# A change to a kernel

A Trainium2 kernel in Tile for eight cores. Each change is traced through the code before it is run; then its result is given, and at the end why.

## The inputs

From the reference program:

~~~python
kernel_name = 'mk_xattn_ffn_d1_seqx_r4_693b3c'
~~~

The reference program's inputs, by name, type and shape, before any split over the cores:

~~~text
x: bfloat16 [8, 512, 256]
ctx_1024: bfloat16 [8, 512, 256]
L0_xattn_Wq: bfloat16 [256, 256]
L0_xattn_Wkv: bfloat16 [256, 512]
L0_xattn_Wout: bfloat16 [256, 256]
L0_xattn_bout: bfloat16 [256]
L0_ffn_q_node_w: bfloat16 [15, 256]
L0_ffn_q_node_b: bfloat16 [15]
L0_ffn_q_w1: bfloat16 [16, 256, 64]
L0_ffn_q_b1: bfloat16 [16, 64]
L0_ffn_q_w2: bfloat16 [16, 64, 256]
L0_ffn_q_b2: bfloat16 [16, 256]
L0_ffn_k_node_w: bfloat16 [15, 256]
L0_ffn_k_node_b: bfloat16 [15]
L0_ffn_k_w1: bfloat16 [16, 256, 64]
L0_ffn_k_b1: bfloat16 [16, 64]
L0_ffn_k_w2: bfloat16 [16, 64, 256]
L0_ffn_k_b2: bfloat16 [16, 256]
L0_ffn_v_node_w: bfloat16 [15, 256]
L0_ffn_v_node_b: bfloat16 [15]
L0_ffn_v_w1: bfloat16 [16, 256, 64]
L0_ffn_v_b1: bfloat16 [16, 64]
L0_ffn_v_w2: bfloat16 [16, 64, 256]
L0_ffn_v_b2: bfloat16 [16, 256]
~~~

## The kernel

This version passes the check below.

~~~python
import numpy as np
import ml_dtypes
from contextlib import ExitStack
from concourse import mybir
import concourse.bass as bass
from concourse.libnrt import CoreAddress
from concourse.replica_groups import get_dma_mask_from_physical, logical_to_physical_core_id
F32 = mybir.dt.float32
BF = mybir.dt.bfloat16
FP = mybir.dt.float16
I32 = mybir.dt.int32
A = mybir.ActivationFunctionType
O = mybir.AluOpType
AX = mybir.AxisListType
PSUM = bass.MemoryType.PSUM
SHIFT = 8.0
DEN_MIN = 2.0 ** -8
DEN_MAX = 60000.0
BIG = float(2.0 ** 100)
TREES = ("q", "k", "v")
ORDER = (1, 0, 2)
def input_shard_spec():
    m = ("core_a", "core_b", "hbm")
    return {"x": (m, None, None), "ctx_1024": (m, None, None)}
def _tree_tables():
    mask = np.zeros((48, 3, 8, 128), np.float32)
    sel = np.zeros((48, 48), np.float32)
    for leaf in range(16):
        cur, col = 0, np.zeros(16, np.float32)
        for lev in range(4):
            bit = (leaf >> (3 - lev)) & 1
            col[cur] = 1.0 if bit else -1.0
            col[15] -= 1.0 if bit else 0.0
            cur = 2 * cur + 1 + bit
        for t in range(3):
            c, half = leaf // 2, leaf % 2
            mask[t * 16:t * 16 + 16, t, c, half * 64:half * 64 + 64] = BIG * col[:, None]
            col3 = col.copy()
            col3[15] += 1.0
            sel[t * 16:t * 16 + 16, t * 16 + leaf] = col3
    return mask.reshape(48, -1), sel
def kernel(tc, ins, outs):
    nc = tc.nc
    bf = ml_dtypes.bfloat16
    mask_np, sel_np = _tree_tables()
    idn = np.zeros((128, 129), np.float32)
    idn[:, 0:128] = np.eye(128)
    idn[:, 128] = -1.0 * (np.arange(128) // 16 % 2 == 1)
    mask_d = nc.inline_tensor(mask_np.astype(bf), name="masktab")
    sel_d = nc.inline_tensor(sel_np.astype(bf), name="seltab")
    idn_d = nc.inline_tensor(idn, name="idn")
    idb_d = nc.inline_tensor(np.eye(128, dtype=bf), name="idb")
    idf_d = nc.inline_tensor(np.eye(128, dtype=np.float16), name="idf")
    with ExitStack() as es:
        es.enter_context(tc.manual_schedule())
        W = es.enter_context(tc.tile_pool(name="w", bufs=1))
        D = es.enter_context(tc.tile_pool(name="d", bufs=1))
        T = es.enter_context(tc.tile_pool(name="t", bufs=2))
        PP = es.enter_context(tc.tile_pool(name="pp", bufs=4))
        psO = es.enter_context(tc.tile_pool(name="psO", bufs=1, space=PSUM))
        psM = es.enter_context(tc.tile_pool(name="psM", bufs=3, space=PSUM))
        psSx = ExitStack()
        psS = psSx.enter_context(tc.tile_pool(name="psS", bufs=1, space=PSUM))
        x = D.tile([128, 4, 256], BF, name="x")
        ctx = D.tile([128, 4, 256], BF, name="ctx")
        idb = W.tile([128, 128], BF, name="idb")
        idf = W.tile([128, 128], FP, name="idf")
        ident = W.tile([128, 129], F32, name="ident")
        wq = W.tile([128, 2, 256], BF, name="wq")
        wkv = W.tile([128, 2, 512], BF, name="wkv")
        wo = W.tile([128, 2, 256], BF, name="wo")
        bo = W.tile([128, 256], BF, name="bo")
        nwt = W.tile([48, 256], BF, name="nwt")
        nb = W.tile([48, 1], BF, name="nb")
        b1r = W.tile([24, 128], BF, name="b1r")
        b2 = W.tile([128, 3, 256], BF, name="b2")
        w1s = W.tile([128, 3, 16, 2, 64], BF, name="w1s")
        w1 = W.tile([128, 3, 2, 16, 64], BF, name="w1")
        w2 = W.tile([128, 3, 8, 256], BF, name="w2")
        mask = W.tile([128, 3, 8, 128], BF, name="mask")
        selw = W.tile([128, 48], BF, name="selw")
        wqd = W.tile([128, 2, 16, 2, 16], BF, name="wqd")
        wkd = W.tile([128, 2, 16, 2, 16], BF, name="wkd")
        V = D.tile([128, 8, 16, 17], FP, name="V")
        gT = D.tile([128, 4, 128], FP, name="gT")
        selT = D.tile([128, 4, 128], FP, name="selT")
        warm = W.tile([128, 512], BF, name="warm")
        epsc = W.tile([128, 1], F32, name="epsc")
        onec = W.tile([128, 1], F32, name="onec")
        mhalf = W.tile([128, 4], F32, name="mhalf")
        nc.gpsimd.memset(warm[:], 0.0)
        nc.gpsimd.memset(nwt[:], 0.0)
        nc.gpsimd.memset(nb[:], 1.0)
        xr = ins["x"][0].rearrange("(t p) d -> p t d", p=128)
        nc.sync.dma_start(out=x[:, 0], in_=xr[:, 0])
        nc.scalar.dma_start(out=idb[:], in_=idb_d[:, :])
        nc.sync.dma_start(out=ctx[:], in_=ins["ctx_1024"][0].rearrange("(t p) d -> p t d", p=128))
        nc.scalar.dma_start(out=ident[:], in_=idn_d[:, :])
        nc.sync.dma_start(out=wkv[:], in_=ins["L0_xattn_Wkv"][:, :].rearrange("(p k) n -> p k n", k=2))
        nc.sync.dma_start(out=wq[:], in_=ins["L0_xattn_Wq"][:, :].rearrange("(p k) n -> p k n", k=2))
        nc.sync.dma_start(out=x[:, 1:4], in_=xr[:, 1:4])
        nc.sync.dma_start(out=wo[:], in_=ins["L0_xattn_Wout"][:, :].rearrange("(p k) n -> p k n", k=2))
        nc.sync.dma_start(out=bo[:], in_=ins["L0_xattn_bout"][:].rearrange("(a n) -> a n", a=1).to_broadcast([128, 256]))
        nc.vector.memset(epsc[:], 1e-5)
        nc.vector.memset(mhalf[:], -0.5)
        nc.vector.memset(onec[:], 1.0)
        nc.scalar.preload_act_table_set("natural_log_exp_and_others")
        nc.gpsimd.memset(V[:, :, :, 16:17], 1.0)
        nc.gpsimd.memset(b2[:].bitcast(I32), 0.0)
        nc.gpsimd.memset(selw[:].bitcast(I32), 0.0)
        nc.vector.memset(gT[:].bitcast(I32), 0.0)
        nc.vector.memset(selT[:].bitcast(I32), 0.0)
        nc.gpsimd.memset(mask[:].bitcast(I32), 0.0)
        for t, n in enumerate(TREES):
            nc.sync.dma_start(out=nwt[t * 16:t * 16 + 15, :], in_=ins[f"L0_ffn_{n}_node_w"][:, :])
            nc.sync.dma_start(out=b1r[t * 8:t * 8 + 8, :], in_=ins[f"L0_ffn_{n}_b1"][:, :].rearrange("(c l) h -> c (l h)", l=2))
            with nc.allow_non_contiguous_dma(reason="small bias vectors"):
                nc.sync.dma_start(out=nb[t * 16:t * 16 + 15, :], in_=ins[f"L0_ffn_{n}_node_b"][:].rearrange("(n a) -> n a", a=1))
            nc.sync.dma_start(out=b2[t * 16:t * 16 + 16, t, :], in_=ins[f"L0_ffn_{n}_b2"][:, :])
        nc.sync.dma_start(out=selw[0:48, :], in_=sel_d[:, :])
        nc.sync.dma_start(out=mask[0:48], in_=mask_d[:, :].rearrange("p (t c j) -> p t c j", t=3, c=8))
        for t in ORDER:
            n = TREES[t]
            nc.sync.dma_start(out=w1s[:, t], in_=ins[f"L0_ffn_{n}_w1"][:, :, :].rearrange("l (p k) h -> p l k h", k=2))
            nc.sync.dma_start(out=w2[:, t], in_=ins[f"L0_ffn_{n}_w2"][:, :, :].rearrange("(c l) h o -> (l h) c o", l=2))
        nc.sync.dma_start(out=idf[:], in_=idf_d[:, :])
        pw = psO.tile([128, 512], F32, name="po")
        def keep_warm(n, cols=512):
            for _ in range(n):
                nc.tensor.matmul(pw[:, 0:cols], warm[:, 0:128], warm[:, 0:cols], start=True, stop=True)
        keep_warm(7)
        xnT = D.tile([128, 2, 512], FP, name="xnT")
        xnL = D.tile([128, 2, 512], FP, name="xnL")
        ctxT = D.tile([128, 2, 512], BF, name="ctxT")
        qx = D.tile([128, 4, 512], FP, name="qx")
        kT = D.tile([128, 4, 1024], FP, name="kT")
        nwT = W.tile([128, 2, 48], BF, name="nwT")
        st = D.tile([128, 4, 6], F32, name="st")
        mv = D.tile([128, 4, 2], F32, name="mv")
        lv = D.tile([128, 4], F32, name="lv")
        rs = D.tile([128, 4], F32, name="rs")
        xf = D.tile([128, 4, 256], F32, name="xf")
        xb = D.tile([128, 4, 256], F32, name="xb")
        b1f = W.tile([128, 24], F32, name="b1f")
        nbneg = W.tile([48, 1], F32, name="nbneg")
        wk4 = wkv[:, :, 0:256].rearrange("p k (h d) -> p k h d", h=16)
        wq4 = wq[:].rearrange("p k (h d) -> p k h d", h=16)
        wkg = [[wkd[:, k, 4 * g:4 * g + 4].rearrange("p h u d -> p (h u d)") for k in range(2)] for g in range(4)]
        wqg = [[wqd[:, k, 4 * g:4 * g + 4].rearrange("p h u d -> p (h u d)") for k in range(2)] for g in range(4)]
        def x_stats(t):
            nc.vector.bn_stats(st[:, t, :], x[:, t, :])
        def x_norm(ts):
            for t in ts:
                nc.vector.bn_aggr(mv[:, t, :], st[:, t, :])
            c = slice(ts[0], ts[-1] + 1)
            if ts[0] > 0:
                nc.gpsimd.tensor_scalar(lv[:, c], mv[:, c, 1], 1e-5, 0.0, op0=O.add, op1=O.add)
                nc.gpsimd.tensor_tensor(rs[:, c], lv[:, c], mhalf[:, 0:len(ts)], op=O.pow)
                return
            nc.scalar.activation(lv[:, c], mv[:, c, 1], A.Ln, bias=epsc[:])
            nc.scalar.activation(rs[:, c], lv[:, c], A.Exp, scale=-0.5)
        def x_scale(ts):
            for t in ts:
                nc.vector.tensor_scalar(xf[:, t, :], x[:, t, :], mv[:, t, 0:1], rs[:, t:t + 1], op0=O.subtract, op1=O.mult)
        def copy(eng, out, in_):
            if eng == "act":
                nc.scalar.copy(out, in_)
            else:
                nc.vector.tensor_copy(out, in_)
        def ctx_t(t):
            pt = psM.tile([128, 2, 128], BF, name="pm")
            for k in range(2):
                nc.tensor.transpose(pt[:, k, :], ctx[:, t, k::2], idb[:])
            nc.scalar.copy(ctxT[:, :, t * 128:t * 128 + 128], pt[:])
        def ctx_k(g, eng):
            pk = psM.tile([128, 512], F32, name="pm")
            for k in range(2):
                nc.tensor.matmul(pk[:], wkg[g][k], ctxT[:, k, :], start=(k == 0), stop=(k == 1))
            copy(eng, kT[:, g, 0:512], pk[:])
        def proj_v(kbs, eng):
            ps = psM.tile([128, len(kbs), 256], F32, name="pm")
            for i, kb in enumerate(kbs):
                src = ctxT if kb < 4 else xnT
                c0 = (kb % 4) * 128
                for k in range(2):
                    nc.tensor.matmul(ps[:, i], src[:, k, c0:c0 + 128], wkv[:, k, 256:512], start=(k == 0), stop=(k == 1))
            copy(eng, V[:, kbs[0]:kbs[-1] + 1, :, 0:16], ps[:].rearrange("p k (h d) -> p k h d", h=16))
        def x_t(t, eng):
            c = slice(t * 128, t * 128 + 128)
            pt = psM.tile([128, 2, 128], F32, name="pm")
            for k in range(2):
                nc.tensor.transpose(pt[:, k, :], xf[:, t, k::2], ident[:, 0:128])
            copy(eng, xnT[:, :, c], pt[:])
            nc.vector.tensor_tensor(xnL[:, :, c], pt[:], xnT[:, :, c], op=O.subtract)
        def proj_q(t, g0, ng, eng):
            c = slice(t * 128, t * 128 + 128)
            ps = psM.tile([128, ng, 128], F32, name="pm")
            for g in range(ng):
                for i, (k, src) in enumerate(((0, xnT), (1, xnT), (0, xnL), (1, xnL))):
                    nc.tensor.matmul(ps[:, g, :], wqg[g0 + g][k], src[:, k, c], start=(i == 0), stop=(i == 3))
            qh = T.tile([128, ng, 128], FP, name="qh")
            copy(eng, qh[:], ps[:])
            nc.vector.scalar_tensor_tensor(qx[:, g0:g0 + ng, c], qh[:], ident[:, 128:129], ps[:], op0=O.mult, op1=O.add)
        def proj_k(t, eng):
            c = slice(t * 128, t * 128 + 128)
            pk = psM.tile([128, 4, 128], F32, name="pm")
            for g in range(4):
                for k in range(2):
                    nc.tensor.matmul(pk[:, g, :], wkg[g][k], xnT[:, k, c], start=(k == 0), stop=(k == 1))
            copy(eng, kT[:, :, 512 + t * 128:640 + t * 128], pk[:])
        def small_weights():
            ptn = psM.tile([128, 2, 48], BF, name="pm")
            for k in range(2):
                nc.tensor.transpose(ptn[:, k, :], nwt[:, k::2], idb[0:48, 0:48])
            nc.vector.tensor_copy(nwT[:], ptn[:])
            ptb = psM.tile([128, 24], BF, name="pm")
            nc.tensor.transpose(ptb[:], b1r[:], idb[0:24, 0:24])
            nc.vector.tensor_copy(b1f[:], ptb[:])
            nc.vector.tensor_scalar(nbneg[:], nb[:], -1.0, None, op0=O.mult)
        x_stats(0)
        x_norm([0])
        x_scale([0])
        for u in range(2):
            for k in range(2):
                nc.vector.tensor_copy(wkd[:, k, :, u, :], wk4[:, k])
        for u in range(2):
            for k in range(2):
                nc.vector.tensor_copy(wqd[:, k, :, u, :], wq4[:, k])
        for t in range(4):
            ctx_t(t)
            if t == 1:
                x_t(0, "act")
        keep_warm(2)
        ctx_k(0, "act")
        keep_warm(1)
        x_stats(1)
        x_stats(2)
        proj_q(0, 0, 2, "act")
        x_stats(3)
        proj_q(0, 2, 2, "act")
        x_norm([1, 2, 3])
        x1 = D.tile([128, 4, 256], F32, name="x1")
        q2T = D.tile([128, 2, 512], FP, name="q2T")
        k2T = D.tile([128, 2, 512], FP, name="k2T")
        v2 = D.tile([128, 4, 256], FP, name="v2")
        every = [D.tile([128, 8, 256], BF, name=f"every{t}") for t in range(4)]
        for t in range(4):
            nc.gpsimd.tensor_add(xb[:, t], x[:, t], bo[:])
        for e in every:
            nc.gpsimd.memset(e[:].bitcast(I32), 0.0)
        class Fill:
            pass
        def s_fill(t, units):
            f = Fill()
            f.units = units
            s = psS.tile([128, 4, 4, 128], F32, name="s")
            for u, (g, kb) in enumerate(units):
                for j in range(4):
                    r = 32 * j
                    nc.tensor.matmul(s[:, j, u, :], kT[r:r + 32, g, kb * 128:kb * 128 + 128],
                                     qx[r:r + 32, g, t * 128:t * 128 + 128], start=True, stop=True,
                                     skip_group_check=True)
            f.P = PP.tile([128, 4, 4, 128], FP, name="P")
            nc.scalar.activation(f.P[:], s[:], A.Exp, bias=-SHIFT, scale=0.25)
            if units[0][1] == 4 + t:
                for j in range(4):
                    nc.gpsimd.affine_select(f.P[:, j], f.P[:, j], pattern=[[0, 4], [1, 128]],
                                            compare_op=O.is_ge, fill=0.0, base=0, channel_multiplier=-1)
            return f
        def av(po, f, first):
            for u, (g, kb) in enumerate(f.units):
                for j in range(4):
                    h = 4 * g + j
                    nc.tensor.matmul(po[:, h, :], f.P[:, j, u, :], V[:, kb, h, :], start=(first and u + j == 0), stop=True,
                                     skip_group_check=True)
        stream = []
        for t in range(4):
            if t == 0:
                fills = [[(g, kb) for kb in range(4)] for g in range(4)]
                fills.insert(2, [(g, 4) for g in range(4)])
            else:
                fills = [[(g, kb) for g in range(4)] for kb in range(4 + t)]
                fills.insert(len(fills) - 2, [(g, 4 + t) for g in range(4)])
            for i, units in enumerate(fills):
                stream.append((t, units, i == len(fills) - 3, i == len(fills) - 1))
        tail = [0]
        xTall = D.tile([128, 4, 2, 2, 128], FP, name="xTall")
        dens = D.tile([128, 4, 16], F32, name="dens")
        flag = W.tile([1, 1], I32, name="flag")
        cnt = W.tile([128, 1], F32, name="cnt")
        cnts = W.tile([1, 8, 16], F32, name="cnts")
        mine = W.tile([1, 16], F32, name="mine")
        nc.gpsimd.memset(mine[:], 0.0)
        nc.gpsimd.memset(cnts[:], 0.0)
        def guard():
            ok = W.tile([128, 64], F32, name="ok")
            df = dens[:].rearrange("p t h -> p (t h)")
            nc.vector.tensor_scalar(ok[:], df, DEN_MIN, None, op0=O.is_ge)
            nc.vector.scalar_tensor_tensor(ok[:], df, DEN_MAX, ok[:], op0=O.is_le, op1=O.mult)
            nc.vector.tensor_reduce(cnt[:], ok[:], axis=AX.X, op=O.add)
        def guard_flag():
            pc = psM.tile([1, 1], F32, name="pm")
            nc.tensor.matmul(pc[:], cnt[:], onec[:], start=True, stop=True)
            nc.vector.tensor_copy(mine[0:1, 0:1], pc[:])
        def chain(t, po, check=True):
            yield 0.0, 0.84, 0.0
            rd = T.tile([128, 16], F32, name="rd")
            nc.vector.tensor_scalar(dens[:, t], po[:, :, 16], DEN_MIN / 2, None, op0=O.max)
            nc.vector.reciprocal(rd[:], dens[:, t])
            o = T.tile([128, 16, 16], F32, name="o")
            nc.vector.tensor_tensor(o[:], po[:, :, 0:16], rd[:].unsqueeze(2).to_broadcast([128, 16, 16]), op=O.mult)
            yield 0.43, 0.8, 0.0
            pt = psM.tile([128, 2, 128], F32, name="pm")
            of = o[:].rearrange("p h d -> p (h d)")
            for k in range(2):
                nc.tensor.transpose(pt[:, k, :], of[:, k::2], ident[:, 0:128])
            oT = T.tile([128, 2, 2, 128], FP, name="oT")
            nc.vector.tensor_copy(oT[:, 0], pt[:])
            nc.vector.tensor_tensor(oT[:, 1], pt[:], oT[:, 0], op=O.subtract)
            yield 0.43, 1.2, 0.68
            ps = psM.tile([128, 256], F32, name="pm")
            for i in range(2):
                for k in range(2):
                    nc.tensor.matmul(ps[:], oT[:, i, k, :], wo[:, k, :], start=(i + k == 0), stop=(i + k == 2))
            nc.vector.tensor_tensor(x1[:, t, :], ps[:], xb[:, t, :], op=O.add)
            st2 = T.tile([128, 6], F32, name="st2")
            mv2 = T.tile([128, 2], F32, name="mv2")
            rs2 = T.tile([128, 1], F32, name="rs2")
            nc.vector.bn_stats(st2[:], x1[:, t, :])
            nc.vector.bn_aggr(mv2[:], st2[:])
            nc.vector.tensor_scalar(rs2[:], mv2[:, 1:2], 1e-5, None, op0=O.add)
            nc.gpsimd.tensor_tensor(rs2[:], rs2[:], mhalf[:, 0:1], op=O.pow)
            yield 0.0, 0.33, 0.0
            xn2 = T.tile([128, 256], F32, name="xn2")
            nc.vector.tensor_scalar(xn2[:], x1[:, t, :], mv2[:, 0:1], rs2[:], op0=O.subtract, op1=O.mult)
            yield 0.43, 0.8, 0.0
            pt = psM.tile([128, 2, 128], F32, name="pm")
            for k in range(2):
                nc.tensor.transpose(pt[:, k, :], xn2[:, k::2], ident[:, 0:128])
            xT = xTall[:, t]
            nc.vector.tensor_copy(xT[:, 0], pt[:])
            nc.vector.tensor_tensor(xT[:, 1], pt[:], xT[:, 0], op=O.subtract)
            yield 0.22, 0.26, 0.0
            ps = psM.tile([48, 128], F32, name="pm")
            for i in range(2):
                for k in range(2):
                    nc.tensor.matmul(ps[:], nwT[:, k, :], xT[:, i, k, :], start=(i + k == 0), stop=(i + k == 2))
            nc.vector.tensor_scalar(gT[0:48, t, :], ps[:], nbneg[:], None, op0=O.is_ge)
            yield 0.06, 0.2, 0.0
            ps = psM.tile([48, 128], F32, name="pm")
            nc.tensor.matmul(ps[:], selw[:], gT[:, t, :], start=True, stop=True)
            nc.vector.tensor_scalar(selT[0:48, t, :], ps[:], 0.0, None, op0=O.max)
            if t == 3 and check:
                guard()
        def ffn(t, order):
            tok = slice(t * 128, t * 128 + 128)
            xT = xTall[:, t]
            hids = {}
            def l1(tr):
                hid = T.tile([128, 8, 128], FP, name="hid", bufs=3)
                hids[tr] = hid
                for g in range(2):
                    for i in range(4):
                        yield 0.165, (0.95 if i == 3 else 0.0), i == 0
                        if i == 0:
                            ph = psM.tile([128, 4, 128], F32, name="pm")
                        c = 4 * g + i
                        nc.tensor.matmul(ph[:, i, :], mask[:, tr, c, :], gT[:, t, :], start=True, stop=False)
                        for k in range(2):
                            nc.tensor.matmul(ph[:, i, :], w1[:, tr, k, 2 * c:2 * c + 2, :].rearrange("p l h -> p (l h)"),
                                             xT[:, 0, k, :], start=False, stop=(k == 1))
                    if tail[0] == 2 or (tail[0] == 1 and g == 1):
                        for i in range(4):
                            c = 4 * g + i
                            nc.scalar.activation(hid[:, c, :], ph[:, i, :], A.Relu, bias=b1f[:, 8 * tr + c:8 * tr + c + 1])
                    else:
                        hb = T.tile([128, 4, 128], FP, name="hb")
                        nc.vector.scalar_tensor_tensor(hb[:], ph[:], -30000.0,
                                                       b1f[:, 8 * tr + 4 * g:8 * tr + 4 * g + 4].unsqueeze(2).to_broadcast([128, 4, 128]),
                                                       op0=O.max, op1=O.add)
                        nc.vector.tensor_scalar(hid[:, 4 * g:4 * g + 4, :], hb[:], 0.0, None, op0=O.max)
            def l2(tr):
                hid = hids[tr]
                for half in range(2):
                    yield 0.48, (0.35 if half else 0.0), half == 0
                    if tr < 2:
                        if half == 0:
                            pq = psM.tile([128, 2, 128], F32, name="pm")
                        nc.tensor.matmul(pq[:, half, :], b2[:, tr, half * 128:half * 128 + 128], selT[:, t, :], start=True, stop=False)
                        for c in range(8):
                            nc.tensor.matmul(pq[:, half, :], w2[:, tr, c, half * 128:half * 128 + 128], hid[:, c, :],
                                             start=False, stop=(c == 7))
                    else:
                        if half == 0:
                            pq = psM.tile([128, 256], F32, name="pm")
                            nc.tensor.matmul(pq[:], selT[:, t, :], b2[:, 2, :], start=True, stop=False)
                        for c in range(4 * half, 4 * half + 4):
                            nc.tensor.matmul(pq[:], hid[:, c, :], w2[:, 2, c, :], start=False, stop=(c == 7))
                if tr < 2:
                    nc.vector.tensor_copy((q2T if tr == 0 else k2T)[:, :, tok], pq[:])
                else:
                    nc.vector.tensor_copy(v2[:, t, :], pq[:])
            a, b, c = order
            yield from l1(a)
            yield from l1(b)
            yield from l2(a)
            if t == 3:
                yield from l2(b)
                yield from l1(c)
            else:
                yield from l1(c)
                yield from l2(b)
            yield from l2(c)
        heavy = []
        chains = []
        class Steps:
            def __init__(self, gen):
                self.gen = gen
                self.cost = next(gen)
            def emit(self):
                self.cost = next(self.gen, None)
            def some(self, n):
                for _ in range(n):
                    self.emit()
        class Clock:
            now = dve = act = exp_end = chain_at = 0.0
            evicted = [0.0] * 3
            def heavy_start(self, step):
                return max(self.now, self.evicted[-3] + 0.06) if step.cost[2] else self.now
            def pick(self, slot):
                for step in heavy:
                    if gate.get(step, 0) <= slot:
                        return step
                return None
            def heavy(self, step):
                pe, dve, alloc = step.cost[0:3]
                self.now = self.heavy_start(step) + pe
                if dve < 0:
                    self.act = max(self.act, self.exp_end, self.now + 0.1) - dve
                    self.evicted.append(self.act)
                elif dve > 0:
                    self.dve = max(self.dve, self.now + 0.1) + dve
                    self.evicted.append(self.dve)
                step.emit()
                if step.cost is None:
                    heavy.remove(step)
            def chain(self):
                step = chains[0]
                pe, dve, post = step.cost
                self.now = max(self.now, self.chain_at if pe else 0.0)
                if pe:
                    self.now = max(self.now, self.evicted[-3] + 0.06) + pe
                self.dve = max(self.dve, self.now + 0.1, self.chain_at) + dve
                if pe:
                    self.evicted.append(self.dve)
                self.chain_at = self.dve + post + 0.08
                step.emit()
                if step.cost is None:
                    chains.pop(0)
        clk, gate = Clock(), {}
        def early0():
            yield 0.43, 0.35, True
            ctx_k(1, "dve")
            yield 0.43, 0.7, True
            proj_k(0, "dve")
            x_scale([1])
            yield 0.43, -0.5, True
            ctx_k(2, "act")
            yield 0.43, 0.35, True
            proj_v([0, 1], "dve")
            yield 0.43, -0.5, True
            proj_v([2, 3], "act")
        def early1():
            yield 0.43, 0.8, True
            x_t(1, "dve")
            yield 0.43, -0.5, True
            ctx_k(3, "act")
        def early2():
            yield 0.22, 0.7, True
            proj_v([4], "dve")
            x_scale([2])
            yield 0.43, 0.83, True
            proj_q(1, 0, 2, "dve")
        def early3():
            yield 0.43, 1.2, True
            proj_q(1, 2, 2, "dve")
            x_scale([3])
        def single(pe, dve, fn, *args):
            yield pe, dve, True
            fn(*args)
        plan = [(0, early0()), (1, early1()), (2, early2()), (3, early3()),
                (4, single(0.43, -0.5, proj_k, 1, "act")), (4, single(0.43, 0.8, x_t, 2, "dve")),
                (5, single(0.22, 0.3, proj_v, [5], "dve")),
                (5, single(0.43, 0.83, proj_q, 2, 0, 2, "dve")), (6, single(0.43, 0.83, proj_q, 2, 2, 2, "dve")),
                (6, single(0.1, 0.3, small_weights)),
                (7, single(0.43, -0.5, proj_k, 2, "act")), (8, single(0.43, 0.8, x_t, 3, "dve")),
                (8, single(0.22, 0.3, proj_v, [6], "dve")),
                (9, single(0.43, 0.83, proj_q, 3, 0, 2, "dve")),
                (9, single(0.43, 0.83, proj_q, 3, 2, 2, "dve")),
                (10, single(0.43, -0.5, proj_k, 3, "act")),
                (10, single(0.22, 0.3, proj_v, [7], "dve"))]
        for slot, gen in plan:
            heavy.append(Steps(gen))
            gate[heavy[-1]] = slot
        held, ready, po = [], [], {}
        def do_av(item):
            t, f, last = item
            first = t not in po
            if first:
                po[t] = psO.tile([128, 16, 17], F32, name="po")
            av(po[t], f, first)
            if last:
                chains.append(Steps(chained(t)))
                clk.chain_at = clk.now
        def chained(t):
            yield from chain(t, po[t])
            heavy.append(Steps(ffn(t, ORDER)))
        for i, (t, units, is_diag, is_last) in enumerate(stream):
            f = s_fill(t, units)
            clk.now = max(clk.now, clk.exp_end + 0.08) + 0.42
            clk.exp_end = max(clk.now + 0.08, clk.act) + 1.76 + (0.3 if i == 0 else 0.0)
            avs = ready
            ready = [(t, f, is_last)]
            if is_diag:
                held, ready = [(t, f, False)], []
            elif is_last:
                avs, held = avs + held, []
            for item in avs:
                had = len(chains)
                do_av(item)
                clk.now += 0.5
                if len(chains) > had == 0:
                    clk.chain()
            if i == 0:
                for _ in range(5):
                    clk.heavy(heavy[0])
            limit = clk.exp_end - 0.02
            while clk.now < limit:
                if chains and (chains[0].cost[0] == 0 or clk.chain_at <= clk.now):
                    if clk.now + chains[0].cost[0] <= limit + 0.1:
                        clk.chain()
                        continue
                step = clk.pick(i)
                if step is not None and clk.heavy_start(step) + step.cost[0] <= limit + 0.1:
                    clk.heavy(step)
                elif chains and clk.chain_at + chains[0].cost[0] <= limit:
                    clk.chain()
                else:
                    n = int((limit - clk.now) / 0.3)
                    if n > 0:
                        pd = psM.tile([128, 512], F32, name="pm")
                        for _ in range(n):
                            nc.tensor.matmul(pd[:], warm[:, 0:128], warm[:], start=True, stop=True)
                    break
            if i in (1, 4, 7):
                tt = ORDER[i // 3]
                nc.gpsimd.tensor_copy(w1[:, tt].bitcast(I32).rearrange("p k l h -> p l k h"), w1s[:, tt].bitcast(I32))
        for item in ready:
            do_av(item)
            clk.now += 0.55
        psSx.close()
        psT = es.enter_context(tc.tile_pool(name="psT", bufs=4, space=PSUM))
        res = [D.tile([128, 256], BF, name=f"res{t}") for t in range(4)]
        mx = [D.tile([128, 2], F32, name=f"mx{t}") for t in range(4)]
        nm = [D.tile([128, 1], F32, name=f"nm{t}") for t in range(4)]
        sm = [D.tile([128, 1], F32, name=f"sm{t}") for t in range(4)]
        rc = [D.tile([128, 1], F32, name=f"rc{t}") for t in range(4)]
        p2 = [D.tile([128, 512], FP, name=f"p2{t}") for t in range(4)]
        pT = [D.tile([128, 4, 128], FP, name=f"pT{t}") for t in range(4)]
        s2, pa = [None] * 4, [None] * 4
        def scores2(t, c0, c1, reduce=True):
            if s2[t] is None:
                s2[t] = psT.tile([128, 512], F32, name="s2")
            for oc in range(2):
                nc.tensor.matmul(s2[t][:, c0:c1], q2T[:, oc, t * 128:t * 128 + 128], k2T[:, oc, c0:c1],
                                 start=(oc == 0), stop=(oc == 1))
            if reduce:
                reduce2(t, c0, c1)
        def reduce2(t, c0, c1):
            i = 0 if c0 == 0 else 1
            nc.vector.tensor_reduce(mx[t][:, i:i + 1], s2[t][:, c0:c1], axis=AX.X, op=O.max)
        def negmax2(t, split=True):
            if split and t < 3:
                nc.vector.tensor_scalar(nm[t][:], mx[t][:, 0:1], mx[t][:, 1:2], -1.0 / 16, op0=O.max, op1=O.mult)
            else:
                nc.vector.tensor_scalar(nm[t][:], mx[t][:, 0:1], -1.0 / 16, None, op0=O.mult)
        def exp2(t):
            nc.scalar.activation(p2[t][:], s2[t][:], A.Exp, bias=nm[t][:], scale=1.0 / 16, accum_out=sm[t][:])
        def finish2(t):
            nc.vector.scalar_tensor_tensor(res[t][:], pa[t][:], rc[t][:], x1[:, t, :], op0=O.mult, op1=O.add)
        def transpose2(t, eng):
            pt = psM.tile([128, 4, 128], FP, name="pm")
            for kb in range(4):
                nc.tensor.transpose(pt[:, kb, :], p2[t][:, kb * 128:kb * 128 + 128], idf[:])
            copy(eng, pT[t][:], pt[:])
        def av2(t, kbs):
            if pa[t] is None:
                pa[t] = psT.tile([128, 256], F32, name="s2")
            for kb in kbs:
                nc.tensor.matmul(pa[t][:], pT[t][:, kb, :], v2[:, kb, :], start=(kb == 0), stop=(kb == 3))
        def scores2_early():
            for t in range(3):
                yield 0.32, 0.47, True
                scores2(t, 0, 384)
        comm = ExitStack()
        heavy.append(Steps(scores2_early()))
        tail[0] = 2
        while chains:
            step = clk.pick(99)
            if chains[0].cost[0] and clk.now < clk.chain_at and step is not None:
                clk.heavy(step)
            else:
                clk.chain()
        last = heavy.pop()
        while heavy:
            clk.heavy(heavy[0])
        tail[0] = 1
        steps = last.some
        cc = comm.enter_context(tc.collective(replica_groups=[list(range(8))],
                                              shared_outs=[cnts[:]] + [e[:] for e in every], sems=5))
        steps(8)
        guard_flag()
        inc = cc.remote_dma_broadcast_einops(cnts[:], mine[:], remote_sem=cc.sems[4], repeat="R p f -> S p R f")
        cc.wait_inc(cc.sems[4], inc, acquire=[cnts[:]])
        steps(8)
        steps(4)
        steps(2)
        for t in range(2):
            scores2(t, 384, 512)
        for t in range(2):
            negmax2(t)
        exp2(0)
        exp2(1)
        steps(6)
        transpose2(0, "dve")
        scores2(2, 384, 512)
        negmax2(2)
        scores2(3, 0, 512)
        negmax2(3)
        transpose2(1, "dve")
        exp2(2)
        exp2(3)
        av2(0, range(3))
        steps(1)
        steps(1)
        av2(1, range(3))
        transpose2(2, "act")
        for t in range(4):
            nc.vector.reciprocal(rc[t][:], sm[t][:])
        av2(0, [3])
        finish2(0)
        av2(1, [3])
        finish2(1)
        transpose2(3, "act")
        av2(2, range(4))
        finish2(2)
        av2(3, range(4))
        finish2(3)
        safe = W.tile([1, 1], F32, name="safe")
        nc.vector.tensor_reduce(safe[:], cnts[:, :, 0], axis=AX.X, op=O.add)
        nc.vector.tensor_scalar(flag[:], safe[:], 8 * 8192 - 0.5, None, op0=O.is_lt)
        def store(t):
            eng = nc.sync if t % 2 == 0 else nc.scalar
            eng.dma_start(out=outs[0][:, t * 128:t * 128 + 128, :].rearrange("r p f -> p r f"), in_=every[t][:])
        for arm in tc.SwitchCoreId([mybir.EngineType.Pool], n=128):
            rank = arm.logical % 8
            chip = [logical_to_physical_core_id(arm.logical - rank + r, arm.node_id_4) for r in range(8)]
            masks = [get_dma_mask_from_physical(c, chip[0]) for c in chip]
            root = CoreAddress.from_physical(chip[0])
            for t in range(4):
                cc.remote_dma(every[t][:, rank, :], res[t][:], remote_sem=cc.sems[t], pid=root.pnc,
                              routing_id=root.rid, dma_engine_mask=masks[rank])
                if rank == 0:
                    cc.wait_inc(cc.sems[t], sum(m.bit_count() for m in masks), acquire=[every[t][:]])
        comm.close()
        for t in range(4):
            store(t)
        unsafe = nc.values_load(flag[0:1, 0:1], min_val=0, max_val=1)
        with tc.If(unsafe != 0, preferred_fallthrough_block=True, label="exact"):
            for t in range(4):
                nkb = 5 + t
                negm = T.tile([128, 128], F32, name="negm")
                nc.vector.memset(negm[:], 0.0)
                for h in range(16):
                    g, r = h // 4, 32 * (h % 4)
                    lq = qx[r:r + 32, g, t * 128:t * 128 + 128]
                    hm = T.tile([128, 3], F32, name="hm")
                    nk = (nkb - 1) * 128
                    parts = [(0, 512)] + ([(512, nk)] if nk > 512 else [])
                    for i, (c0, c1) in enumerate(parts):
                        sq = psT.tile([128, 512], F32, name="s2")
                        nc.tensor.matmul(sq[:, 0:c1 - c0], lq, kT[r:r + 32, g, c0:c1], start=True, stop=True)
                        nc.vector.tensor_reduce(hm[:, i:i + 1], sq[:, 0:c1 - c0], axis=AX.X, op=O.max)
                    sq = psT.tile([128, 128], F32, name="s2")
                    nc.tensor.matmul(sq[:], lq, kT[r:r + 32, g, nk:nk + 128], start=True, stop=True)
                    sd = T.tile([128, 128], F32, name="sd")
                    nc.vector.tensor_copy(sd[:], sq[:])
                    nc.gpsimd.affine_select(sd[:], sd[:], pattern=[[-1, 128]], compare_op=O.is_ge, fill=-3.0e38,
                                            base=0, channel_multiplier=1)
                    n = len(parts)
                    nc.vector.tensor_reduce(hm[:, n:n + 1], sd[:], axis=AX.X, op=O.max)
                    nc.vector.tensor_reduce(negm[:, h:h + 1], hm[:, 0:n + 1], axis=AX.X, op=O.max, negate=True)
                pt = psM.tile([128, 128], F32, name="pm")
                nc.tensor.transpose(pt[:], negm[:], ident[:, 0:128])
                nmT = T.tile([128, 128], F32, name="nmT")
                nc.vector.tensor_copy(nmT[:], pt[:])
                po = psO.tile([128, 16, 17], F32, name="po")
                for h in range(16):
                    g, r = h // 4, 32 * (h % 4)
                    for b0 in range(0, nkb, 4):
                        nb_ = min(4, nkb - b0)
                        sT = psT.tile([128, 4, 128], F32, name="s2")
                        for b in range(nb_):
                            kb = b0 + b
                            nc.tensor.matmul(sT[:, b, :], ident[:, h:h + 1].to_broadcast([128, 128]), nmT[:],
                                             start=(b == 0), stop=False, skip_group_check=True)
                        for b in range(nb_):
                            kb = b0 + b
                            nc.tensor.matmul(sT[:, b, :], kT[r:r + 32, g, kb * 128:kb * 128 + 128],
                                             qx[r:r + 32, g, t * 128:t * 128 + 128], start=False, stop=True,
                                             skip_group_check=True)
                        P = PP.tile([128, 4, 128], FP, name="P")
                        nc.scalar.activation(P[:, 0:nb_], sT[:, 0:nb_], A.Exp, scale=0.25)
                        if b0 + nb_ == nkb:
                            nc.gpsimd.affine_select(P[:, nb_ - 1], P[:, nb_ - 1], pattern=[[1, 128]],
                                                    compare_op=O.is_ge, fill=0.0, base=0, channel_multiplier=-1)
                        for b in range(nb_):
                            nc.tensor.matmul(po[:, h, :], P[:, b, :], V[:, b0 + b, h, :], start=(h + b0 + b == 0), stop=True,
                                             skip_group_check=True)
                for _ in chain(t, po, False):
                    pass
                for _ in ffn(t, ORDER):
                    pass
            for t in range(4):
                s2[t], pa[t] = None, None
            for t in range(4):
                scores2(t, 0, 512)
                negmax2(t, False)
                exp2(t)
                transpose2(t, "dve")
                nc.vector.reciprocal(rc[t][:], sm[t][:])
            for t in range(4):
                av2(t, range(4))
                finish2(t)
            with tc.collective(replica_groups=[list(range(8))], shared_outs=[e[:] for e in every], sems=4) as cc:
                for t in range(4):
                    inc = cc.remote_dma_broadcast_einops(every[t][:], res[t][:], remote_sem=cc.sems[t],
                                                         repeat="R p f -> S p R f")
                for t in range(4):
                    cc.wait_inc(cc.sems[t], inc, acquire=[every[t][:]])
            for t in range(4):
                store(t)
~~~

## The check

Each version is built for the chip and then run in the instruction-level simulator with its race detector on. The run must end, and the outputs must be finite and agree with the reference within bounds. A version can fail by a data race, a semaphore race, a deadlock, NaN or inf, wrong values, a read of memory that it has not written, or a refusal by the build. The simulator fills memory that was never written with NaN and refuses most reads of bytes that still belong to an earlier tile. Tile gives a tile its slot at its first write; tiles of one tag take their slots in the order in which the code first writes them, while other ready work may be reordered; a deadlock over slots is found when the kernel is built.

## Change 1, to the kernel above

~~~diff
--- before.py
+++ after.py
@@ -209,10 +209,12 @@
                     nc.tensor.matmul(pk[:, g, :], wkg[g][k], xnT[:, k, c], start=(k == 0), stop=(k == 1))
             copy(eng, kT[:, :, 512 + t * 128:640 + t * 128], pk[:])
         def small_weights():
+            yield 0.1, 0.15, True
             ptn = psM.tile([128, 2, 48], BF, name="pm")
             for k in range(2):
                 nc.tensor.transpose(ptn[:, k, :], nwt[:, k::2], idb[0:48, 0:48])
             nc.vector.tensor_copy(nwT[:], ptn[:])
+            yield 0.05, 0.25, True
             ptb = psM.tile([128, 24], BF, name="pm")
             nc.tensor.transpose(ptb[:], b1r[:], idb[0:24, 0:24])
             nc.vector.tensor_copy(b1f[:], ptb[:])
@@ -309,7 +311,7 @@
             nc.vector.reciprocal(rd[:], dens[:, t])
             o = T.tile([128, 16, 16], F32, name="o")
             nc.vector.tensor_tensor(o[:], po[:, :, 0:16], rd[:].unsqueeze(2).to_broadcast([128, 16, 16]), op=O.mult)
-            yield 0.43, 0.8, 0.0
+            yield 0.37, 0.8, 0.0
             pt = psM.tile([128, 2, 128], F32, name="pm")
             of = o[:].rearrange("p h d -> p (h d)")
             for k in range(2):
@@ -317,7 +319,7 @@
             oT = T.tile([128, 2, 2, 128], FP, name="oT")
             nc.vector.tensor_copy(oT[:, 0], pt[:])
             nc.vector.tensor_tensor(oT[:, 1], pt[:], oT[:, 0], op=O.subtract)
-            yield 0.43, 1.2, 0.68
+            yield 0.4, 1.2, 0.68
             ps = psM.tile([128, 256], F32, name="pm")
             for i in range(2):
                 for k in range(2):
@@ -333,14 +335,14 @@
             yield 0.0, 0.33, 0.0
             xn2 = T.tile([128, 256], F32, name="xn2")
             nc.vector.tensor_scalar(xn2[:], x1[:, t, :], mv2[:, 0:1], rs2[:], op0=O.subtract, op1=O.mult)
-            yield 0.43, 0.8, 0.0
+            yield 0.37, 0.8, 0.0
             pt = psM.tile([128, 2, 128], F32, name="pm")
             for k in range(2):
                 nc.tensor.transpose(pt[:, k, :], xn2[:, k::2], ident[:, 0:128])
             xT = xTall[:, t]
             nc.vector.tensor_copy(xT[:, 0], pt[:])
             nc.vector.tensor_tensor(xT[:, 1], pt[:], xT[:, 0], op=O.subtract)
-            yield 0.22, 0.26, 0.0
+            yield 0.28, 0.26, 0.0
             ps = psM.tile([48, 128], F32, name="pm")
             for i in range(2):
                 for k in range(2):
@@ -361,7 +363,7 @@
                 hids[tr] = hid
                 for g in range(2):
                     for i in range(4):
-                        yield 0.165, (0.95 if i == 3 else 0.0), i == 0
+                        yield 0.2, (0.0 if i < 3 else -1.0 if tail[0] else 0.95), i == 0
                         if i == 0:
                             ph = psM.tile([128, 4, 128], F32, name="pm")
                         c = 4 * g + i
@@ -382,7 +384,7 @@
             def l2(tr):
                 hid = hids[tr]
                 for half in range(2):
-                    yield 0.48, (0.35 if half else 0.0), half == 0
+                    yield 0.59, (0.35 if half else 0.0), half == 0
                     if tr < 2:
                         if half == 0:
                             pq = psM.tile([128, 2, 128], F32, name="pm")
@@ -440,7 +442,7 @@
                     self.evicted.append(self.act)
                 elif dve > 0:
                     self.dve = max(self.dve, self.now + 0.1) + dve
-                    self.evicted.append(self.dve)
+                    self.evicted.append(self.dve - (0.28 if dve == 0.95 else 0.0))
                 step.emit()
                 if step.cost is None:
                     heavy.remove(step)
@@ -459,46 +461,46 @@
                     chains.pop(0)
         clk, gate = Clock(), {}
         def early0():
-            yield 0.43, 0.35, True
+            yield 0.53, 0.35, True
             ctx_k(1, "dve")
-            yield 0.43, 0.7, True
+            yield 0.53, 0.7, True
             proj_k(0, "dve")
             x_scale([1])
-            yield 0.43, -0.5, True
+            yield 0.53, -0.5, True
             ctx_k(2, "act")
-            yield 0.43, 0.35, True
+            yield 0.53, 0.35, True
             proj_v([0, 1], "dve")
-            yield 0.43, -0.5, True
+            yield 0.53, -0.5, True
             proj_v([2, 3], "act")
         def early1():
-            yield 0.43, 0.8, True
+            yield 0.37, 0.8, True
             x_t(1, "dve")
-            yield 0.43, -0.5, True
+            yield 0.53, -0.5, True
             ctx_k(3, "act")
         def early2():
-            yield 0.22, 0.7, True
+            yield 0.27, 0.7, True
             proj_v([4], "dve")
             x_scale([2])
-            yield 0.43, 0.83, True
+            yield 0.53, 0.83, True
             proj_q(1, 0, 2, "dve")
         def early3():
-            yield 0.43, 1.2, True
+            yield 0.53, 1.2, True
             proj_q(1, 2, 2, "dve")
             x_scale([3])
         def single(pe, dve, fn, *args):
             yield pe, dve, True
             fn(*args)
         plan = [(0, early0()), (1, early1()), (2, early2()), (3, early3()),
-                (4, single(0.43, -0.5, proj_k, 1, "act")), (4, single(0.43, 0.8, x_t, 2, "dve")),
-                (5, single(0.22, 0.3, proj_v, [5], "dve")),
-                (5, single(0.43, 0.83, proj_q, 2, 0, 2, "dve")), (6, single(0.43, 0.83, proj_q, 2, 2, 2, "dve")),
-                (6, single(0.1, 0.3, small_weights)),
-                (7, single(0.43, -0.5, proj_k, 2, "act")), (8, single(0.43, 0.8, x_t, 3, "dve")),
-                (8, single(0.22, 0.3, proj_v, [6], "dve")),
-                (9, single(0.43, 0.83, proj_q, 3, 0, 2, "dve")),
-                (9, single(0.43, 0.83, proj_q, 3, 2, 2, "dve")),
-                (10, single(0.43, -0.5, proj_k, 3, "act")),
-                (10, single(0.22, 0.3, proj_v, [7], "dve"))]
+                (4, single(0.53, -0.5, proj_k, 1, "act")), (4, single(0.37, 0.8, x_t, 2, "dve")),
+                (5, single(0.27, 0.3, proj_v, [5], "dve")),
+                (5, single(0.53, 0.83, proj_q, 2, 0, 2, "dve")), (6, single(0.53, 0.83, proj_q, 2, 2, 2, "dve")),
+                (7, small_weights()),
+                (7, single(0.53, -0.5, proj_k, 2, "act")), (8, single(0.37, 0.8, x_t, 3, "dve")),
+                (8, single(0.27, 0.3, proj_v, [6], "dve")),
+                (9, single(0.53, 0.83, proj_q, 3, 0, 2, "dve")),
+                (9, single(0.53, 0.83, proj_q, 3, 2, 2, "dve")),
+                (10, single(0.53, -0.5, proj_k, 3, "act")),
+                (10, single(0.27, 0.3, proj_v, [7], "dve"))]
         for slot, gen in plan:
             heavy.append(Steps(gen))
             gate[heavy[-1]] = slot
@@ -536,14 +538,14 @@
                     clk.heavy(heavy[0])
             limit = clk.exp_end - 0.02
             while clk.now < limit:
-                if chains and (chains[0].cost[0] == 0 or clk.chain_at <= clk.now):
+                if chains and clk.chain_at <= max(clk.now, clk.dve):
                     if clk.now + chains[0].cost[0] <= limit + 0.1:
                         clk.chain()
                         continue
                 step = clk.pick(i)
                 if step is not None and clk.heavy_start(step) + step.cost[0] <= limit + 0.1:
                     clk.heavy(step)
-                elif chains and clk.chain_at + chains[0].cost[0] <= limit:
+                elif chains and (chains[0].cost[0] == 0 or clk.chain_at + chains[0].cost[0] <= limit):
                     clk.chain()
                 else:
                     n = int((limit - clk.now) / 0.3)
@@ -600,14 +602,14 @@
                 nc.tensor.matmul(pa[t][:], pT[t][:, kb, :], v2[:, kb, :], start=(kb == 0), stop=(kb == 3))
         def scores2_early():
             for t in range(3):
-                yield 0.32, 0.47, True
-                scores2(t, 0, 384)
+                yield 0.4, 0.0, False
+                scores2(t, 0, 384, False)
         comm = ExitStack()
         heavy.append(Steps(scores2_early()))
         tail[0] = 2
         while chains:
             step = clk.pick(99)
-            if chains[0].cost[0] and clk.now < clk.chain_at and step is not None:
+            if clk.now + 0.1 < clk.chain_at and step is not None:
                 clk.heavy(step)
             else:
                 clk.chain()
@@ -623,6 +625,8 @@
         inc = cc.remote_dma_broadcast_einops(cnts[:], mine[:], remote_sem=cc.sems[4], repeat="R p f -> S p R f")
         cc.wait_inc(cc.sems[4], inc, acquire=[cnts[:]])
         steps(8)
+        for t in range(3):
+            reduce2(t, 0, 384)
         steps(4)
         steps(2)
         for t in range(2):
@@ -640,16 +644,14 @@
         transpose2(1, "dve")
         exp2(2)
         exp2(3)
+        steps(2)
         av2(0, range(3))
-        steps(1)
-        steps(1)
-        av2(1, range(3))
-        transpose2(2, "act")
         for t in range(4):
             nc.vector.reciprocal(rc[t][:], sm[t][:])
         av2(0, [3])
         finish2(0)
-        av2(1, [3])
+        transpose2(2, "act")
+        av2(1, range(4))
         finish2(1)
         transpose2(3, "act")
         av2(2, range(4))
~~~

### Trace

1. The diff, in order.
- `small_weights` becomes a two-step generator: step one writes `nwT`, step two writes `b1f` and `nbneg`. Each allocates one `psM` tile, tag `pm` (3 slots).
- Yield costs in `chain`, `l1`, `l2`, `early0`..`early3` and `plan` change; only the build-time `Clock` reads them.
- `Clock.heavy` records evictions 0.28 earlier when `dve == 0.95`.
- `plan`: `small_weights` moves from gate 6 to gate 7.
- The stream loop tests `clk.chain_at <= max(clk.now, clk.dve)`, and its `elif` admits zero-PE chain steps.
- `scores2_early` drops its reductions; `reduce2(t, 0, 384)` comes later (`mx`, `s2` tiles).
- The drain loop `while chains` gets a new test.
- Tail: `steps(2)` precedes `av2(0, range(3))`; `av2(1, range(4))` follows `transpose2(2, "act")`.

2. The tail first. Does `ffn(3)` still finish before its results are read? It has 8+8+2+2+8+2 = 30 yields. The calls 8, 8, 4, 2, 6, 2 sum to 30. `v2[:, 3]` is written by the last emit, inside `steps(2)`, ahead of `av2(0, [3])`. Closed by that count.

3. `psT`, tag `s2`, 4 slots: `s2[0..2]` early, `s2[3]` fourth, then `pa[0]` needs the slot of `s2[0]`. Its readers `reduce2(0, ...)` and `exp2(0)` precede `av2(0, range(3))` in the code. `pa[1]` likewise follows `exp2(1)`; `pa[2]` and `pa[3]` follow `exp2(2)` and `exp2(3)`. `reduce2` for t = 0, 1, 2 fills `mx[t][:, 0:1]` before `negmax2(t)`; column 1 comes from `scores2(t, 384, 512)`. No slot cycle appears.

4. The clock decides the emission order, and the dependencies follow emission order. Question: does every producer in `plan` still come before its consumer? The consumers of `small_weights` are in `chain`: the step `yield 0.28, 0.26, 0.0` uses `nwT[:, k, :]` in matmuls and `nbneg[:]` in `nc.vector.tensor_scalar(gT[0:48, t, :], ps[:], nbneg[:], None, op0=O.is_ge)`. The loop must be run with numbers.

5. Slot 0: `now` 0.50, `exp_end` 0.58+1.76+0.3 = 2.64. The five forced `early0` steps cost 0.53 each, so `now` 3.15, `dve` 3.07, `act` 3.75; last evictions 3.14, 3.07, 3.75.
Slot 1: `now` 3.57, `exp_end` 3.75+1.76 = 5.51, after AV 4.07. `early1` emits both steps: `now` 4.97, `dve` 5.34, `act` 6.01. `ctx_k(3)` is therefore out before slot 4.
Slot 2: `now` 6.01, `exp_end` 7.85, after AV 6.51. `early2` emits both: `now` 7.31, `dve` 8.41.
Slot 3: `now` 8.35, no AV, `exp_end` 10.19. `early3`: `now` 8.88, `dve` 10.18. All of `qx` for t = 1 is out before slot 5.

6. Slot 4: `now` 10.69, `exp_end` 12.53, two AVs bring 11.69, limit 12.51. `proj_k(1)`: 12.22, `act` 13.03. `x_t(2)`: 12.59 against 12.61, so it is emitted; `dve` 12.69+0.8 = 13.49.
Slot 5: `now` 13.03, `exp_end` 14.87. The last AV of t = 0 appends chain 0 with `chain_at` 13.03; `now` 13.53, and the immediate `clk.chain()` gives `dve` 13.63+0.84 = 14.47, `chain_at` 14.55. The test 14.55 <= 14.47 fails, so `proj_v([5])` goes: `now` 13.80, `dve` 14.77. Now 14.55 <= 14.77, and chain step 2 goes: `now` 14.55+0.37 = 14.92, `dve` 15.82, `chain_at` 15.90.

7. Slot 6: `now` 15.37, `exp_end` 17.21, after AV 15.87, limit 17.19. 15.90 is above both 15.87 and 15.82, so `proj_q(2, 0, 2)` goes: `now` 16.40, `dve` 17.33. Chain step 3: `now` 16.80, `dve` 18.53, `chain_at` 18.53+0.68+0.08 = 19.29. `proj_q(2, 2, 2)` would end at 17.33 against 17.29 and does not fit. The new `elif` then emits the zero-PE step 4: `dve` 19.29+0.33 = 19.62, `chain_at` 19.70. Filler, break.
`small_weights` is behind `proj_q(2, 2, 2)` in `heavy` and its gate is 7, so it is not emitted in this slot.

8. Slot 7: `now` 17.71, `exp_end` 19.55, after AV 18.21, limit 19.53. 19.70 <= 19.62 fails, so `pick(7)` returns `proj_q(2, 2, 2)`: `now` 18.74, `dve` 20.45. Now 19.70 <= 20.45, and 18.74+0.37 = 19.11 is within 19.63, so chain step 5 (the `xn2` transposes) goes: `now` 19.70+0.37 = 20.07, `dve` 21.25, `chain_at` 21.33. `now` is past the limit, so `small_weights` is still not emitted.

9. Slot 8: `now` 20.49, `exp_end` 22.33, after AV 20.99, limit 22.31. 21.33 <= max(20.99, 21.25) fails. `pick(8)` returns `small_weights`, first in the list with gate 7. Step one costs 0.1, 0.15: `now` 21.09, `dve` 21.40. It writes `nwT` only and stops at `yield 0.05, 0.25, True`.
The loop next tests the chain: 21.33 <= max(21.09, 21.40) holds, and 21.09+0.28 = 21.37 <= 22.41. `clk.chain()` emits step 6. Its matmuls find `nwT` written, but its `tensor_scalar` takes `nbneg[:]`, whose only writer, `nc.vector.tensor_scalar(nbneg[:], nb[:], -1.0, None, op0=O.mult)`, is still in the unemitted half.

10. Is that margin an accident? The chain left `chain_at` at `dve` + 0.08, and the first half adds at least 0.15 to `dve`. So when that half is emitted with the chain waiting at step 6, the new test always passes within the limit. The other close comparisons are 12.59 against 12.61 and 17.33 against 17.29, both far above rounding. The old form wrote all three tiles in a single emit.

11. Does another line fill `nbneg` first? It is created by `nbneg = W.tile([48, 1], F32, name="nbneg")` in a one-buffer pool, with no memset and no DMA; `nb` is initialised, but it is a different tile. The late write comes after the read in program order, so dependency tracking would make it wait for the read. `b1f` is safe: `ffn(0)` joins the end of `heavy`, behind `small_weights`.

12. Remaining place: the drain loop. Chain 2 starts at slot 18, with eight fills before `scores2_early` is appended, and chains are preferred when ready; no fault was established there, though the clock was not run that far.

13. Forecast: the first fault is fixed at build time on every schedule. For t = 0, the vector comparison against `nbneg` is emitted before any write of `nbneg`, so it reads memory never written. A refusal while building, or NaN from the fill, is a less likely way to report the same fault.

Verdict before the run: it reads memory that it has not written, or goes out of bounds (chance of passing: 4 in 100).

### Result

The version read memory that it had not written, or went out of bounds.

~~~text
concourse.bass_interp.WorkerFailure: Worker process crashed during simulation: 1 (exit code 1), 2 (exit code 1), 3 (exit code 1), 4 (exit code 1), 5 (exit code 1), 6 (exit code 1), 7 (exit code 1), 8 (exit code 1)
Worker 1 raised RuntimeError: Attempt to read data for sbuf tensor nbneg_208 (id: 46) accessed memory that's uninitialized
(The other workers' errors are in this exception's `raised`, and on stderr.)
~~~

## Trying a fix

Step 9 found this fault, and step 11 excluded another writer. The message's uninitialized tensor, `nbneg_208`, is `nbneg`, read by chain 0's `is_ge` before the second half of `small_weights` is emitted. Its only write must precede `yield 0.05, 0.25, True`, beside the write of `nwT`.

~~~diff
--- before.py
+++ after.py
@@ -215,9 +215,9 @@
                 nc.tensor.transpose(ptn[:, k, :], nwt[:, k::2], idb[0:48, 0:48])
             nc.vector.tensor_copy(nwT[:], ptn[:])
+            nc.vector.tensor_scalar(nbneg[:], nb[:], -1.0, None, op0=O.mult)
             yield 0.05, 0.25, True
             ptb = psM.tile([128, 24], BF, name="pm")
             nc.tensor.transpose(ptb[:], b1r[:], idb[0:24, 0:24])
             nc.vector.tensor_copy(b1f[:], ptb[:])
-            nc.vector.tensor_scalar(nbneg[:], nb[:], -1.0, None, op0=O.mult)
         x_stats(0)
         x_norm([0])
~~~

The yields and costs stay, so the clock picks the same order: the first half in slot 8 now writes `nwT` and `nbneg` before chain step 6 reads both. `b1f` stays in the second half, ahead of `ffn(0)` in `heavy`. No tile or slot is added. The remaining risk is a fault that the first one hid, in the untraced drain loop or the reordered tail; the 30 emits and the `s2` slots argue against one. Chance of passing: 90 in 100.

The patched version passed the check.

The run confirms that `nbneg` is written before its read, and that the build, the race detector and the output bounds accept the rest of the change; the patched version was not run on a chip. The patch cures the fault by moving one line. The two-step split, gate 7 and all yield costs stay. It gives up only the placement of the `nbneg` write in the second half, so the estimates 0.15 and 0.25 stay as they were written for the other split.

## Why change 1 failed

Program order comes from the build-time `Clock`, and dependencies follow emission order: a write emitted after a read waits for that read and cannot feed it. A yield inside a unit lets a chain step come between its writes. Before the change, `small_weights` wrote all three tiles in one emit, so no reader could come between them. The same order would stand on a chip: tile 0's routing scores would be compared against whatever bytes `nbneg` held.

The trace in hindsight. Steps 9 and 10 decided it, and their sums hold: 20.99+0.1 = 21.09, 21.25+0.15 = 21.40, and 21.33 <= 21.40. Step 10 says too much with "always passes within the limit": the test on `dve` always holds there, but the chain step must also fit, and here 21.37 against 22.41 gives it room. Its list of close comparisons also leaves out step 7's 15.90 against 15.87, which is above rounding as well. Step 4 places the consumers of `small_weights` in `chain` alone; `b1f` is read in `l1` of `ffn`, which step 11 takes into account. The slot sums of steps 5 to 8 recount the same.

The message bears out step 11 that no other line fills `nbneg` first. It names the tile but not the reading instruction; the chain comparison is the only line that reads it.

The patched version keeps every yield, cost and gate, so the clock picks the same sequence of steps as in the failing version. Its pass therefore settles steps 2 and 3, and the drain loop that step 12 left uncounted, for that sequence in the simulator.

To carry over. When a build-time clock picks the emission order and a change splits a unit that writes several tiles, check for each tile that its part is emitted before the first reader; a gate or cost estimate does not ensure it.
